# A change to a kernel

A Trainium2 kernel in raw Bass. Each change is traced through the code before it is run; then its result is given, and at the end why.

## The inputs

From the reference program:

~~~python
kernel_name = 'mk_adj_preln_d4_adj_r2_3e9f16'
~~~

The reference program's inputs, by name, type and shape:

~~~text
x: float32 [128, 128, 256]
adj: int32 [128, 128]
L0_gnn_W_heads: float32 [4, 256, 256]
L0_gnn_a_heads: float32 [4, 512]
L0_gnn_W_out: float32 [1024, 256]
L0_gnn_a_out: float32 [512]
L0_gnn_w1: float32 [256, 256]
L0_gnn_b1: float32 [256]
L0_gnn_w2: float32 [256, 256]
L0_gnn_b2: float32 [256]
L0_gnn_ln_gamma: float32 [256]
L0_gnn_ln_beta: float32 [256]
L1_gnn_Wq: float32 [256, 256]
L1_gnn_bq: float32 [256]
L1_gnn_Wk: float32 [256, 256]
L1_gnn_bk: float32 [256]
L1_gnn_Wv: float32 [256, 256]
L1_gnn_bv: float32 [256]
L1_gnn_Wo: float32 [256, 256]
L1_gnn_bo: float32 [256]
L2_gnn_W: float32 [256, 512]
L2_gnn_b: float32 [256]
L3_gnn_W: float32 [256, 128]
L3_gnn_a: float32 [2, 128, 1]
~~~

## The kernel

This version passes the check below. Parts that the changes do not touch are left out, as marked.

~~~python
import concourse.bass as bass
from concourse import mybir
from contextlib import ExitStack
ALU = mybir.AluOpType
ACT = mybir.ActivationFunctionType
AX = mybir.AxisListType
F32 = mybir.dt.float32
BF16 = mybir.dt.bfloat16
I32 = mybir.dt.int32
EPS = 1e-5
MASKED = -1e11
SLOPE_L0 = 0.01
SLOPE_L3 = 0.2
HEADS_L1 = 8
# ... lines 15 to 44 stand in the diff
              wqT, bq, wkT, bk, wvT, bv, woT, bo, wijT, b_l2, w_l3, a_l3, out):
    GRAPHS, N, D = x.shape
    P = 128
    assert N == P and D == 2 * P
    K = D // P
    H0 = w_heads.shape[0]
    HD = H0 * D
    KH = HD // P
    DH = D // HEADS_L1
    HPC = P // DH
    F3 = w_l3.shape[1]
    SCALE = float(DH) ** -0.5
    with ExitStack() as ctx:
        def sb(name, shape, dt=F32):
            return ctx.enter_context(nc.sbuf_tensor(name, shape, dt))
        def ps(name, shape):
            return ctx.enter_context(nc.psum_tensor(name, shape, F32))
        def sem(name):
# ... lines 63 to 69 stand in the diff
        adjT = sb("adjT", [P, P])
        mask = sb("mask", [P, P], BF16)
# ... lines 72 to 78 stand in the diff
        w1_w = sb("w1_w", [P, K, D])
        w2_w = sb("w2_w", [P, K, D])
        b1_c = sb("b1_c", [P, K])
        b2_b = sb("b2_b", [P, D])
        gamma_b = sb("gamma_b", [P, D])
# ... lines 84 to 88 left out
        bq_c = sb("bq_c", [P, K])
        bk_c = sb("bk_c", [P, K])
        bv_b = sb("bv_b", [P, D])
        bo_b = sb("bo_b", [P, D])
        wij_w = sb("wij_w", [P, K, 2 * D])
        bl2_b = sb("bl2_b", [P, D])
        w3_w = sb("w3_w", [P, K, F3 + 2])
        a3_b = sb("a3_b", [P, 2 * F3])
        products = sb("products", [P, D])
# ... lines 98 to 104 stand in the diff
        attnT = sb("attnT", [P, H0, P])
# ... lines 106 to 112 stand in the diff
        C_y, C_g = sb("C_y_t", [P, D]), sb("C_g_t", [P, D])
        C_st, C_mv, C_ve, C_rs = sb("C_st", [P, 6]), sb("C_mv", [P, 2]), sb("C_ve", [P, 1]), sb("C_rs", [P, 1])
        D_st, D_mv, D_ve, D_rs = sb("D_st", [P, 6]), sb("D_mv", [P, 2]), sb("D_ve", [P, 1]), sb("D_rs", [P, 1])
# ... lines 116 to 122 stand in the diff
        D_o, D_oT = sb("D_o_t", [P, D]), sb("D_oT_t", [P, D])
        E_st, E_mv, E_ve, E_rs = sb("E_st", [P, 6]), sb("E_mv", [P, 2]), sb("E_ve", [P, 1]), sb("E_rs", [P, 1])
# ... lines 125 to 131 stand in the diff
        pB = ps("pB", [P, 2, 512])
        pC = ps("pC", [P, 512])
        pD = ps("pD", [P, 2, 512])
        pE = ps("pE", [P, 512])
        S = {name: sem(name) for name in STEP_SEMAPHORES}
        weights_loaded = sem("weights_loaded")
        zeroed = sem("zeroed")
        consts_built = sem("consts_built")
        adj_ready = sem("adj_ready")
# ... lines 141 to 146 stand in the diff
            return xs[:, g % SLOTS, :]
# ... lines 148 to 154 stand in the diff
                eng.wait_ge(S[name], g)
        def rounds(eng, order, steps):
            def one(i):
                for name in order:
                    g = i - CHAINS.index(name[0])
# ... lines 160 to 179 left out
            (a0_b[:, :, :].rearrange("p h d -> p (h d)"), a_heads.rearrange("h d -> (h d)").partition_broadcast(P)),
        ]
        loads = [(adj_i[:, :], adj)]
        loads += [(wh_w[:, c, :, :], w_heads[:, c * P:(c + 1) * P, :].rearrange("h p d -> p h d")) for c in range(K)]
        loads += [(wout_w[:, :, 0:D], w_out.rearrange("(k p) d -> p k d", p=P)),
# ... lines 185 to 190 stand in the diff
        def _(sp):
            for dst, src in loads:
                sp.dma_start(dst, src).then_inc(weights_loaded, 16)
            def load(g, freed):
                if freed:
# ... lines 196 to 207 left out
                load(g + SLOTS, freed=True)
            for g in range(GRAPHS - SLOTS, GRAPHS):
                sp.wait_ge(stored, 16 * g)
                store(g)
            sp.wait_ge(stored, 16 * GRAPHS)
# ... lines 213 to 231 stand in the diff
                    done(pool, chain + var, g)
                    pool.tensor_tensor(rs[:, :], ve[:, :], minus_half[:, :], ALU.pow).then_inc(S[chain + result], 1)
                return step
            def C_xb(g):
                done(pool, "A_z", g)
                pool.tensor_tensor(slot(g), slot(g), beta_b[:, :], ALU.add).then_inc(S["C_xb"], 1)
            def C_hb_step(g):
                done(pool, "C_h", g)
                pool.tensor_tensor(C_hb[:, :], C_h[:, :], b2_b[:, :], ALU.add).then_inc(S["C_hb"], 1)
            def D_xb(g):
                done(pool, "D_z", g)
                pool.tensor_tensor(slot(g), slot(g), bo_b[:, :], ALU.add).then_inc(S["D_xb"], 1)
            def E_right(g):
# ... lines 245 to 247 left out
                pool.tensor_tensor(right, right, E_h[:, 0:F3], ALU.add).then_inc(S["E_right"], 1)
            rounds(pool, POOL_ORDER, {
# ... lines 250 to 252 left out
                "E_rstd": rstd("E", "_var", "_rstd", E_ve, E_rs),
                "E_rstd3": rstd("E", "_var3", "_rstd3", E_ve, E_rs), "E_right": E_right,
            })
        @block.scalar
        def _(act):
# ... lines 258 to 263 stand in the diff
                    act.activation(dst, src, ACT.Relu).then_inc(S[signal], 1)
                return step
            def copy(after, signal, dst, src):
                def step(g):
                    done(act, after, g)
                    act.activation(dst, src, ACT.Copy).then_inc(S[signal], 1)
                return step
            def A_whc_hi(g):
                done(act, "A_wh_hi", g)
                done_before(act, "B_o", g)
                act.activation(whs[:, 2:4, :].rearrange("p h d -> p (h d)"), pA[:, 1, :], ACT.Copy).then_inc(S["A_whc_hi"], 1)
            def A_whc_lo(g):
                done(act, "A_wh_lo", g)
                act.activation(whs[:, 0:2, :].rearrange("p h d -> p (h d)"), pA[:, 0, :], ACT.Copy).then_inc(S["A_whc_lo"], 1)
            def A_slope(g):
                done(act, "A_s", g)
# ... lines 280 to 288 stand in the diff
                act.activation(attnT[:, :, :].rearrange("p h m -> p (h m)"), pA[:, 1, :], ACT.Copy).then_inc(S["A_attn"], 1)
# ... lines 290 to 298 stand in the diff
                act.activation(wh2[:, :], pB[:, 0, 0:D + 2], ACT.Copy).then_inc(S["B_whc"], 1)
            def slope(chain, dst, src, alpha):
                def step(g):
                    done(act, chain + "_s", g)
                    act.activation(dst, src, ACT.Copy, scale=alpha).then_inc(S[chain + "_slope"], 1)
                return step
            def exp_and_sum(chain, t, minus_max, total):
                def step(g):
                    done(act, chain + "_max", g)
                    act.activation(t[:, :], t[:, :], ACT.Exp, bias=minus_max[:, :], accum_out=total[:, :])\
                       .then_inc(S[chain + "_exp"], 1)
                return step
            def C_oexp(g):
                done(act, "C_o", g)
                done(act, "C_recip", g)
                act.activation(C_e[:, :], pC[:, 0:D], ACT.Exp, scale=C_rec[:, :]).then_inc(S["C_oexp"], 1)
            def C_hidc(g):
                done(act, "C_hid", g)
                act.activation(C_hid[:, 0:P], pC[:, 0:P], ACT.Relu, bias=b1_c[:, 0:1])
# ... lines 318 to 329 stand in the diff
                act.activation(E_h[:, :], pE[:, 0:F3 + 2], ACT.Copy).then_inc(S["E_hc"], 1)
# ... lines 331 to 337 stand in the diff
                "C_oexp": C_oexp,
                "C_hTc": copy("C_hT", "C_hTc", C_hT[:, :], pC[:, D:2 * D]),
# ... lines 340 to 346 stand in the diff
                "E_hc": E_hc,
                "E_slope": slope("E", E_l[:, :], pE[:, 384:512], SLOPE_L3),
                "E_exp": exp_and_sum("E", E_l, E_m, E_sum),
                "E_attn": copy("E_pT", "E_attn", E_aT[:, :], pE[:, 256:384]),
            })
# ... lines 352 to 358 stand in the diff
            dve.tensor_scalar(products[:, 0:P], adj_f[:, :], 0.0, -1.0, ALU.is_gt, ALU.add).then_inc(deg_ready, 1)
# ... lines 360 to 368 stand in the diff
                     for c in range(KH) for t in range(2)]
            dots += [(w3_w[:, c, 0:F3], a3_b[:, t * F3:(t + 1) * F3], w3_w[:, c, F3 + t:F3 + t + 1])
                     for c in range(K) for t in range(2)]
            for w, a, dot in dots:
                dve.tensor_tensor_reduce(products[:, 0:a.shape[1]], w, a, 1.0, 0.0, ALU.mult, ALU.add, dot)\
                   .then_inc(dve_setup, 1)
                count += 1
# ... lines 376 to 385 stand in the diff
                    dve.bn_aggr(mv[:, :], st[:, :]).then_inc(S[chain + "_moments" + suffix], 1)
                    done(dve, chain + "_moments" + suffix, g)
                    dve.tensor_scalar(ve[:, :], mv[:, 1:2], EPS, None, ALU.add).then_inc(S[chain + "_var" + suffix], 1)
                return stats
            def normalise(chain, suffix, z, mv, rs):
                def step(g):
                    done(dve, chain + "_rstd" + suffix, g)
                    dve.tensor_scalar(z[:, :], slot(g), mv[:, 0:1], rs[:, 0:1], ALU.subtract, ALU.mult)\
                       .then_inc(S[chain + "_z" + suffix], 1)
                return step
            def copy(after, signal, dst, src):
                def step(g):
# ... lines 398 to 417 stand in the diff
                    last = dve.tensor_scalar(A_l[:, h, :], A_l[:, h, :], A_rec[:, h:h + 1], None, ALU.mult)
                last.then_inc(S["A_norm"], 1)
            def B_h(g):
                done(dve, "B_exp", g)
                dve.tensor_scalar(B_e[:, :], B_e[:, :], 1.0, -1.0, ALU.min, ALU.add).then_inc(S["B_min"], 1)
                done(dve, "B_min", g)
                dve.tensor_tensor(B_e[:, :], pB[:, :, :].rearrange("p b n -> p (b n)"), B_e[:, :], ALU.max)\
                   .then_inc(S["B_h"], 1)
            def minus_max(chain, m, t, scores):
                def step(g):
                    done(dve, chain + "_slope", g)
                    dve.tensor_tensor(t[:, :], scores, t[:, :], ALU.max).then_inc(S[chain + "_leaky"], 1)
                    done(dve, chain + "_leaky", g)
                    dve.tensor_reduce(m[:, :], t[:, :], AX.X, ALU.max, negate=True).then_inc(S[chain + "_max"], 1)
                return step
            def recip(chain, r, total):
                def step(g):
                    done(dve, chain + "_exp", g)
                    dve.reciprocal(r[:, :], total[:, :]).then_inc(S[chain + "_recip"], 1)
                return step
            def C_h_step(g):
                done(dve, "C_oexp", g)
                dve.tensor_scalar(C_e[:, :], C_e[:, :], 1.0, -1.0, ALU.min, ALU.add).then_inc(S["C_min"], 1)
                done(dve, "C_min", g)
                done_before(dve, "C_hb", g)
                dve.scalar_tensor_tensor(out=C_h[:, :], in0=pC[:, 0:D], scalar=C_rec[:, :], in1=C_e[:, :],
                                         op0=ALU.mult, op1=ALU.max).then_inc(S["C_h"], 1)
            def C_y_step(g):
                done(dve, "C_ffn", g)
                done(dve, "C_hb", g)
                dve.tensor_tensor(C_y[:, :], pC[:, D:2 * D], C_hb[:, :], ALU.add).then_inc(S["C_y"], 1)
# ... lines 449 to 451 left out
            C_stats = norm_steps(lambda g: C_y[:, :], "C", "", C_st, C_mv, C_ve, C_after_y)
            def C_x1(g):
                dve.scalar_tensor_tensor(out=C_g[:, :], in0=C_y[:, :], scalar=C_mv[:, 0:1], in1=gamma_b[:, :],
                                         op0=ALU.subtract, op1=ALU.mult).then_inc(S["C_g"], 1)
# ... lines 456 to 458 left out
                dve.scalar_tensor_tensor(out=slot(g), in0=C_g[:, :], scalar=C_rs[:, 0:1], in1=slot(g),
                                         op0=ALU.mult, op1=ALU.add).then_inc(S["C_x1"], 1)
            def D_kc(g):
                done(dve, "D_kv", g)
                for c in range(K):
                    src = pD[:, 1, c * P:(c + 1) * P].unsqueeze(1).to_broadcast([P, HPC, P])
                    own = head_of[:, :].unsqueeze(2).to_broadcast([P, HPC, P])
                    last = dve.scalar_tensor_tensor(out=D_k[:, c, :, :], in0=src, scalar=bk_c[:, c:c + 1], in1=own,
# ... lines 467 to 485 stand in the diff
                                  D_rec[:, :].unsqueeze(2).to_broadcast([P, HEADS_L1, DH]), ALU.mult)\
                   .then_inc(S["D_on"], 1)
            def D_x2(g):
                done(dve, "D_out", g)
                done(dve, "D_xb", g)
                dve.tensor_tensor(slot(g), pD[:, 1, D:2 * D], slot(g), ALU.add).then_inc(S["D_x2"], 1)
            def E_mj_step(g):
                done(dve, "E_m", g)
                dve.tensor_tensor(E_mj[:, :], pE[:, D:2 * D], bl2_b[:, :], ALU.add).then_inc(S["E_mj"], 1)
                dve.scalar_tensor_tensor(out=slot(g), in0=pE[:, 0:D], scalar=deg[:, :], in1=slot(g),
                                         op0=ALU.mult, op1=ALU.add).then_inc(S["E_xm"], 1)
            def E_x3(g):
                done(dve, "E_am", g)
                done(dve, "E_xm", g)
                dve.tensor_tensor(slot(g), pE[:, 0:D], slot(g), ALU.add).then_inc(S["E_x3"], 1)
                E_stats3(g)
            E_stats3 = norm_steps(slot, "E", "3", E_st, E_mv, E_ve, lambda g: done(dve, "E_x3", g))
            def E_left(g):
                done(dve, "E_o", g)
                done(dve, "E_recip", g)
                left = xs[:, g % SLOTS, 0:F3]
                dve.scalar_tensor_tensor(out=left, in0=pE[:, 384:512], scalar=E_rec[:, :], in1=left,
                                         op0=ALU.mult, op1=ALU.add).then_inc(S["E_left"], 1)
# ... lines 509 to 542 stand in the diff
                return last
            def add_mask(dst, heads):
                m = mask[:, :] if heads == 1 else mask[:, :].unsqueeze(1).to_broadcast([P, heads, P])
                pe.matmul(dst, ident_bf[:, :], m, start=True, stop=False)
            def project(dst, hT, w):
                for k in range(K):
                    last = pe.matmul(dst, hT[:, k * P:(k + 1) * P], w[:, k, :], start=(k == 0), stop=(k == K - 1))
                return last
            def A_zT(g):
# ... lines 552 to 573 stand in the diff
                done(pe, "A_norm", g)
                transposes(pA[:, 1, :], A_l[:, :, :].rearrange("p h m -> p (h m)"), H0).then_inc(S["A_pT"], 1)
            def B_o(g):
                done(pe, "A_attn", g)
                done_before(pe, "B_whc", g)
                for h in range(H0):
                    last = pe.matmul(pB[:, h // 2, (h % 2) * D:(h % 2 + 1) * D], attnT[:, h, :], whs[:, h, :],
                                     start=True, stop=True)
                last.then_inc(S["B_o"], 1)
# ... lines 583 to 603 stand in the diff
            def C_pT(g):
                done(pe, "C_exp", g)
                pe.transpose(pC[:, P:2 * P], C_l[:, :], ident[:, :]).then_inc(S["C_pT"], 1)
            def C_o(g):
                done(pe, "C_attn", g)
                pe.matmul(pC[:, 0:D], C_aT[:, :], wh2[:, 0:D], start=True, stop=True).then_inc(S["C_o"], 1)
            def C_hT_step(g):
                done(pe, "C_h", g)
                transposes(pC[:, D:2 * D], C_h, K).then_inc(S["C_hT"], 1)
            def transposed_product(dst, w, hT):
                for c in range(K):
                    for k in range(K):
                        last = pe.matmul(dst[:, c * P:(c + 1) * P], w[:, k, c * P:(c + 1) * P], hT[:, k * P:(k + 1) * P],
                                         start=(k == 0), stop=(k == K - 1))
                return last
            def C_hid_step(g):
                done(pe, "C_hTc", g)
                transposed_product(pC[:, 0:D], w1_w, C_hT).then_inc(S["C_hid"], 1)
            def C_ffn(g):
                done(pe, "C_hidc", g)
                project(pC[:, D:2 * D], C_hid, w2_w).then_inc(S["C_ffn"], 1)
            def D_zT(g):
# ... lines 626 to 657 stand in the diff
            def D_out(g):
                done(pe, "D_oTc", g)
                project(pD[:, 1, D:2 * D], D_oT, wo_w).then_inc(S["D_out"], 1)
            def E_zT(g):
                done(pe, "E_z", g)
                done_before(pe, "E_left", g)
                transposes(pE[:, 0:D], E_z, K).then_inc(S["E_zT"], 1)
            def E_m(g):
                done(pe, "E_hT", g)
                project(pE[:, :], E_hT, wij_w).then_inc(S["E_m"], 1)
            def E_am(g):
                done(pe, "E_mj", g)
                done(pe, "E_xm", g)
                pe.matmul(pE[:, 0:D], adjT[:, :], E_mj[:, :], start=True, stop=True).then_inc(S["E_am"], 1)
            def E_zT3(g):
                done(pe, "E_z3", g)
                transposes(pE[:, D:2 * D], E_z, K).then_inc(S["E_zT3"], 1)
            def E_h_step(g):
# ... lines 676 to 683 stand in the diff
            def E_pT(g):
                done(pe, "E_exp", g)
                pe.transpose(pE[:, 256:384], E_l[:, :], ident[:, :]).then_inc(S["E_pT"], 1)
            def E_o(g):
# ... lines 688 to 698 stand in the diff
            })
def kernel(**inputs):
    import numpy as np
    import concourse.bacc as bacc
    from concourse import mybir as mb
# ... lines 704 to 732 left out
~~~

## The check

Each version is built for the chip and then run in the instruction-level simulator with its race detector on. The run must end, and the outputs must be finite and agree with the reference within bounds. A version can fail by a data race, a semaphore race, a deadlock, NaN or inf, wrong values, a read of memory that it has not written, or a refusal by the build. The simulator fills memory that was never written with NaN and refuses most reads of bytes that still belong to an earlier tile.

## Change 1, to the kernel above

~~~diff
--- before.py
+++ after.py
@@ -15,30 +15,30 @@
 SLOTS = 8
 CHAINS = "ABCDE"
 PE_ORDER = """
-B_o D_zT C_fT D_qkv A_zT E_zT C_s A_wh D_s E_m A_fT C_pT B_hT C_o E_am A_s C_hT E_zT3 D_pT B_wh E_h C_hid E_fT
-D_o E_s C_ffn D_oT A_pT D_out E_pT E_o
+B_o C_fT D_zT C_s D_q E_zT D_k.0 C_pT D_kv C_o E_m D_s.0 C_hT A_zT D_s A_f A_wh_hi C_hid E_am A_wh_lo C_ffn
+A_fT D_pT B_hT E_zT3 A_s D_o.0 E_h B_wh.0 D_o E_fT B_wh.1 E_s D_oT B_wh.2 D_out E_pT A_pT E_o B_wh
 """.split()
 ACT_ORDER = """
-D_hT B_exp A_hT D_qc E_hT C_slope C_exp A_whc_hi A_whc_lo C_attn D_exp C_oexp B_hTc_lo A_slope E_hT3 C_hTc
-D_pTc_lo A_exp B_whc E_hc C_hidc E_slope D_oTc E_exp A_attn E_attn
+D_hT C_slope B_exp C_exp E_hT D_qc C_attn C_oexp A_hT C_hTc A_whc_hi C_hidc D_exp A_whc_lo D_pTc B_hTc E_hT3
+A_slope E_hc A_exp E_slope D_oTc E_exp E_attn A_attn B_whc
 """.split()
 DVE_ORDER = """
-D_stats A_stats D_z E_stats A_z C_fTc E_z B_h D_kc D_vc C_max A_fcopy C_recip D_max E_mj A_fTc B_hTc_hi E_x3
-C_h E_z3 A_max D_pTc_hi A_norm E_fTc D_on E_max C_y E_recip C_x1 D_x2 E_left
+D_stats A_stats D_z C_fcopy E_stats C_fTc E_z C_max B_h C_recip D_kc D_vc A_z C_h A_fcopy E_mj D_max E_x3
+A_fTc E_z3 C_y C_x1 A_max E_fcopy E_fTc D_on E_max A_norm E_recip D_x2 E_left
 """.split()
 POOL_ORDER = """
-C_xb D_rstd A_rstd D_xb E_rstd E_rstd3 C_hb E_right C_rstd
+C_xb D_rstd A_rstd E_rstd E_rstd3 C_hb C_rstd E_right D_xb
 """.split()
 STEP_SEMAPHORES = """
-A_stats A_moments A_var A_rstd A_z A_zT A_hT A_f A_fcopy A_wh_hi A_wh_lo A_whc_hi A_whc_lo A_fT A_fTc A_s A_slope A_leaky
-A_max A_shift A_exp A_sum A_recip A_norm A_pT A_attn
-B_o B_exp B_min B_h B_hT B_hTc_lo B_hTc_hi B_wh B_whc
-C_fT C_fTc C_s C_slope C_leaky C_max C_exp C_recip C_pT C_attn C_o C_oexp C_min C_h C_hb C_hT C_hTc C_hid C_hidc C_ffn C_y
+A_stats A_moments A_var A_rstd A_z A_zT A_hT A_f A_fhi A_frest A_fmid A_fcopy A_wh_hi A_wh_lo A_whc_hi A_whc_lo A_fT A_fTc A_s A_slope A_leaky
+A_max A_exp A_recip A_norm A_pT A_attn
+B_o B_exp B_min B_h B_hT B_hTc B_wh B_whc
+C_fhi C_frest C_fmid C_fcopy C_fT C_fTc C_s C_slope C_leaky C_max C_exp C_recip C_pT C_attn C_o C_oexp C_min C_h C_hb C_hT C_hTc C_hid C_hidc C_ffn C_y
 C_stats C_moments C_var C_rstd C_xb C_g C_x1
-D_stats D_moments D_var D_rstd D_z D_xb D_zT D_hT D_q D_kv D_qc D_kc D_vc D_s D_max D_shift D_exp D_pT D_pTc_lo D_pTc_hi
+D_stats D_moments D_var D_rstd D_z D_xb D_zT D_hT D_q D_kv D_qc D_kc D_vc D_s D_max D_exp D_pT D_pTc
 D_o D_recip D_on D_oT D_oTc D_out D_x2
 E_stats E_moments E_var E_rstd E_z E_zT E_hT E_m E_mj E_xm E_am E_x3
-E_stats3 E_moments3 E_var3 E_rstd3 E_z3 E_zT3 E_hT3 E_h E_hc E_fT E_fTc E_s E_slope E_leaky E_max E_exp E_recip E_pT E_attn
+E_stats3 E_moments3 E_var3 E_rstd3 E_z3 E_zT3 E_hT3 E_h E_hc E_fhi E_frest E_fmid E_fcopy E_fT E_fTc E_s E_slope E_leaky E_max E_exp E_recip E_pT E_attn
 E_o E_left E_right
 """.split()
 def gnn_stack(nc, x, adj, w_heads, a_heads, w_out, a_out, w1, b1, w2, b2, gamma, beta,
@@ -63,7 +63,8 @@
             return ctx.enter_context(nc.semaphore(name))
         ident = sb("ident", [P, P])
         ident_bf = sb("ident_bf", [P, P], BF16)
-        rows = sb("rows", [2 * H0, 2 * H0, P])
+        pick0 = sb("pick0", [P, 2 * H0, P], BF16)
+        pick = sb("pick", [P, 2, P], BF16)
         head_of = sb("head_of", [P, HPC])
         adj_i = sb("adj_i", [P, P], I32)
         adj_f = sb("adj_f", [P, P])
@@ -72,7 +73,7 @@
         deg = sb("deg", [P, 1])
         minus_half = sb("minus_half", [P, 1])
         wh_w = sb("wh_w", [P, K, H0, D])
-        wa_w = sb("wa_w", [P, K, 2 * H0])
+        wa_w = sb("wa_w", [P, K, P])
         a0_b = sb("a0_b", [P, H0, 2 * D])
         wout_w = sb("wout_w", [P, KH, D + 2])
         aout_b = sb("aout_b", [P, 2 * D])
@@ -98,7 +99,8 @@
         xs = sb("xs", [P, SLOTS, D])
         A_st, A_mv, A_ve, A_rs = sb("A_st", [P, 6]), sb("A_mv", [P, 2]), sb("A_ve", [P, 1]), sb("A_rs", [P, 1])
         A_z, A_hT = sb("A_z_t", [P, D]), sb("A_hT_t", [P, D])
-        A_f, A_fT = sb("A_f_t", [P, 2 * H0]), sb("A_fT_t", [2 * H0, P])
+        A_f3, A_frest = sb("A_f3", [P, 3 * 2 * H0], BF16), sb("A_frest_t", [P, 2 * H0])
+        A_fT = sb("A_fT_t", [P, P], BF16)
         A_l = sb("A_l", [P, H0, P])
         A_m, A_sum, A_rec = sb("A_m", [P, H0]), sb("A_sum_t", [P, H0]), sb("A_rec", [P, H0])
         whs = sb("whs", [P, H0, D])
@@ -106,7 +108,7 @@
         B_e = sb("B_e", [P, HD])
         B_hT = sb("B_hT_t", [P, KH, P])
         wh2 = sb("wh2", [P, D + 2])
-        C_fT = sb("C_fT_t", [2, P])
+        C_f3, C_frest, C_fT = sb("C_f3", [P, 3 * 2], BF16), sb("C_frest_t", [P, 2]), sb("C_fT_t", [P, P], BF16)
         C_l, C_aT = sb("C_l", [P, P]), sb("C_aT", [P, P])
         C_m, C_sum, C_rec = sb("C_m", [P, 1]), sb("C_sum", [P, 1]), sb("C_rec", [P, 1])
         C_e, C_h, C_hb, C_hT, C_hid = (sb(n, [P, D]) for n in ("C_e", "C_h_t", "C_hb_t", "C_hT_t", "C_hid_t"))
@@ -116,7 +118,7 @@
         D_z, D_hT = sb("D_z_t", [P, D]), sb("D_hT_t", [P, D])
         D_q = sb("D_q_t", [P, K, P])
         D_k = sb("D_k_t", [P, K, HPC, P])
-        D_v = sb("D_v_t", [P, HEADS_L1, DH + 1])
+        D_v = sb("D_v_t", [P, HEADS_L1 + P // (DH + 1), DH + 1])
         D_s = sb("D_s_t", [P, HEADS_L1, P])
         D_pT = sb("D_pT_t", [P, HEADS_L1, P])
         D_m, D_rec = sb("D_m", [P, HEADS_L1]), sb("D_rec", [P, HEADS_L1])
@@ -125,7 +127,7 @@
         E_z, E_hT = sb("E_z_t", [P, D]), sb("E_hT_t", [P, D])
         E_mj = sb("E_mj_t", [P, D])
         E_h = sb("E_h_t", [P, F3 + 2])
-        E_fT = sb("E_fT_t", [2, P])
+        E_f3, E_frest, E_fT = sb("E_f3", [P, 3 * 2], BF16), sb("E_frest_t", [P, 2]), sb("E_fT_t", [P, P], BF16)
         E_l, E_aT = sb("E_l", [P, P]), sb("E_aT", [P, P])
         E_m, E_sum, E_rec = sb("E_m_t", [P, 1]), sb("E_sum", [P, 1]), sb("E_rec", [P, 1])
         pA = ps("pA", [P, 2, 512])
@@ -141,6 +143,7 @@
         adjT_done = sem("adjT_done")
         deg_ready = sem("deg_ready")
         dve_setup = sem("dve_setup")
+        bq_scaled = sem("bq_scaled")
         x_loaded = sem("x_loaded")
         stored = sem("stored")
         def slot(g):
@@ -148,7 +151,7 @@
         def done(eng, name, g):
             eng.wait_ge(S[name], g + 1)
         def done_apart(eng, name, g):
-            eng.wait_ge(consts_built, 4)
+            eng.wait_ge(consts_built, BUILT)
             done(eng, name, g)
         def done_before(eng, name, g):
             if not (isinstance(g, int) and g == 0):
@@ -185,6 +188,8 @@
                   (w3_w[:, :, 0:F3], w_l3.rearrange("(k p) d -> p k d", p=P))]
         loads += [(t[:, :, :], w.rearrange("(k p) d -> p k d", p=P))
                   for t, w in ((w1_w, w1), (w2_w, w2), (wq_w, wqT), (wk_w, wkT), (wv_w, wvT), (wo_w, woT), (wij_w, wijT))]
+        ZEROED, BUILT = 10, 9
+        DVE_SETUP = 4 + 2 * (K * H0 + KH + K)
         LOADED = 16 * (len(loads) + len(small_loads))
         block = ctx.enter_context(nc.Block())
         @block.sync
@@ -213,19 +218,31 @@
         @block.gpsimd
         def _(pool):
             pool.memset(ident[:, :], 0.0).then_inc(zeroed, 1)
-            pool.memset(rows[:, :, :], 0.0).then_inc(zeroed, 1)
+            pool.memset(pick0[:, :, :], 0.0).then_inc(zeroed, 1)
+            pool.memset(pick[:, :, :], 0.0).then_inc(zeroed, 1)
             pool.memset(head_of[:, :], 1.0).then_inc(zeroed, 1)
             pool.memset(minus_half[:, :], -0.5).then_inc(zeroed, 1)
-            pool.wait_ge(zeroed, 4)
+            for t in (A_fT, C_fT, E_fT):
+                pool.memset(t[:, :], 0.0).then_inc(zeroed, 1)
+            pool.memset(wa_w[:, :, :], 0.0).then_inc(zeroed, 1)
+            pool.memset(D_v[:, :, :], 1.0).then_inc(zeroed, 1)
+            pool.wait_ge(zeroed, ZEROED)
             pool.affine_select(out=ident[:, :], in_=ident[:, :], compare_op=ALU.not_equal, fill=1.0, base=0,
                                pattern=[[-1, P]], channel_multiplier=1).then_inc(consts_built, 1)
-            pool.affine_select(out=rows[:, :, :], in_=rows[:, :, :], compare_op=ALU.not_equal, fill=1.0, base=0,
-                               pattern=[[-1, 2 * H0], [0, P]], channel_multiplier=1).then_inc(consts_built, 1)
             pool.affine_select(out=head_of[:, :], in_=head_of[:, :], compare_op=ALU.is_ge, fill=0.0, base=0,
                                pattern=[[-DH, HPC]], channel_multiplier=1).then_inc(consts_built, 1)
-            pool.wait_ge(consts_built, 3)
+            pool.wait_ge(consts_built, 2)
             pool.affine_select(out=head_of[:, :], in_=head_of[:, :], compare_op=ALU.is_ge, fill=0.0, base=DH - 1,
                                pattern=[[DH, HPC]], channel_multiplier=-1).then_inc(consts_built, 1)
+            built = 3
+            for t, logits in ((pick0, 2 * H0), (pick, 2)):
+                for part in range(3):
+                    pool.affine_select(out=t[:, :, :], in_=t[:, :, :], compare_op=ALU.not_equal, fill=1.0,
+                                       base=-part * logits, pattern=[[-1, logits], [0, P]], channel_multiplier=1)\
+                        .then_inc(consts_built, 1)
+                    built += 1
+                    pool.wait_ge(consts_built, built)
+            assert built == BUILT
             pool.wait_ge(weights_loaded, LOADED)
             def rstd(chain, var, result, ve, rs):
                 def step(g):
@@ -258,6 +275,7 @@
             for dst, src in small_loads:
                 act.dma_start(dst, src).then_inc(weights_loaded, 16)
             act.wait_ge(weights_loaded, LOADED)
+            act.wait_ge(bq_scaled, 1)
             def relu_copy(after, signal, dst, src):
                 def step(g):
                     done(act, after, g)
@@ -280,9 +298,11 @@
                 act.activation(A_l[:, :, :].rearrange("p h m -> p (h m)"), pA[:, 0, :], ACT.Copy, scale=SLOPE_L0)\
                    .then_inc(S["A_slope"], 1)
             def A_exp(g):
-                done(act, "A_shift", g)
-                flat = A_l[:, :, :].rearrange("p h m -> p (h m)")
-                act.activation(flat, flat, ACT.Exp).then_inc(S["A_exp"], 1)
+                done(act, "A_max", g)
+                for h in range(H0):
+                    last = act.activation(A_l[:, h, :], A_l[:, h, :], ACT.Exp, bias=A_m[:, h:h + 1],
+                                          accum_out=A_sum[:, h:h + 1])
+                last.then_inc(S["A_exp"], 1)
             def A_attn(g):
                 done(act, "A_pT", g)
                 done_before(act, "B_o", g)
@@ -290,9 +310,10 @@
             def B_exp(g):
                 done(act, "B_o", g)
                 act.activation(B_e[:, :], pB[:, :, :].rearrange("p b n -> p (b n)"), ACT.Exp).then_inc(S["B_exp"], 1)
-            def B_hTc_lo(g):
+            def B_hTc(g):
                 done(act, "B_hT", g)
-                act.activation(B_hT[:, 0:4, :].rearrange("p k n -> p (k n)"), pB[:, 0, :], ACT.Copy).then_inc(S["B_hTc_lo"], 1)
+                act.activation(B_hT[:, :, :].rearrange("p k n -> p (k n)"), pB[:, :, :].rearrange("p b n -> p (b n)"),
+                               ACT.Copy).then_inc(S["B_hTc"], 1)
             def B_whc(g):
                 done(act, "B_wh", g)
                 done_before(act, "C_o", g)
@@ -318,12 +339,16 @@
                 act.activation(C_hid[:, P:D], pC[:, P:D], ACT.Relu, bias=b1_c[:, 1:2]).then_inc(S["C_hidc"], 1)
             def D_qc(g):
                 done(act, "D_q", g)
-                act.activation(D_q[:, 0, :], pD[:, 0, 0:P], ACT.Identity, bias=bq_c[:, 0:1])
-                act.activation(D_q[:, 1, :], pD[:, 0, P:D], ACT.Identity, bias=bq_c[:, 1:2]).then_inc(S["D_qc"], 1)
+                for c in range(K):
+                    last = act.activation(D_q[:, c, :], pD[:, 0, c * P:(c + 1) * P], ACT.Identity,
+                                          bias=bq_c[:, c:c + 1], scale=SCALE)
+                last.then_inc(S["D_qc"], 1)
             def D_exp(g):
-                done(act, "D_shift", g)
-                flat = D_s[:, :, :].rearrange("p h m -> p (h m)")
-                act.activation(flat, flat, ACT.Exp, scale=SCALE).then_inc(S["D_exp"], 1)
+                done(act, "D_max", g)
+                for h in range(HEADS_L1):
+                    last = act.activation(D_s[:, h, :], pD[:, h // HPC, (h % HPC) * P:(h % HPC + 1) * P], ACT.Exp,
+                                          bias=D_m[:, h:h + 1])
+                last.then_inc(S["D_exp"], 1)
             def E_hc(g):
                 done(act, "E_h", g)
                 done_before(act, "E_right", g)
@@ -331,7 +356,7 @@
             rounds(act, ACT_ORDER, {
                 "A_hT": relu_copy("A_zT", "A_hT", A_hT[:, :], pA[:, 0, 0:D]),
                 "A_whc_hi": A_whc_hi, "A_whc_lo": A_whc_lo, "A_slope": A_slope, "A_exp": A_exp, "A_attn": A_attn,
-                "B_exp": B_exp, "B_hTc_lo": B_hTc_lo, "B_whc": B_whc,
+                "B_exp": B_exp, "B_hTc": B_hTc, "B_whc": B_whc,
                 "C_slope": slope("C", C_l[:, :], pC[:, 0:P], SLOPE_L0),
                 "C_exp": exp_and_sum("C", C_l, C_m, C_sum),
                 "C_attn": copy("C_pT", "C_attn", C_aT[:, :], pC[:, P:2 * P]),
@@ -340,7 +365,8 @@
                 "C_hidc": C_hidc,
                 "D_hT": relu_copy("D_zT", "D_hT", D_hT[:, :], pD[:, 0, 0:D]),
                 "D_qc": D_qc, "D_exp": D_exp,
-                "D_pTc_lo": copy("D_pT", "D_pTc_lo", D_pT[:, 0:4, :].rearrange("p h n -> p (h n)"), pD[:, 0, :]),
+                "D_pTc": copy("D_pT", "D_pTc", D_pT[:, :, :].rearrange("p h n -> p (h n)"),
+                              pD[:, :, :].rearrange("p b n -> p (b n)")),
                 "D_oTc": copy("D_oT", "D_oTc", D_oT[:, :], pD[:, 1, 0:D]),
                 "E_hT": relu_copy("E_zT", "E_hT", E_hT[:, :], pE[:, 0:D]),
                 "E_hT3": relu_copy("E_zT3", "E_hT3", E_hT[:, :], pE[:, D:2 * D]),
@@ -352,7 +378,7 @@
         @block.vector
         def _(dve):
             dve.wait_ge(weights_loaded, LOADED)
-            dve.wait_ge(consts_built, 4)
+            dve.wait_ge(consts_built, BUILT)
             dve.tensor_copy(adj_f[:, :], adj_i[:, :]).then_inc(adj_ready, 1)
             dve.wait_ge(adj_ready, 1)
             dve.tensor_reduce(deg[:, :], adj_f[:, :], AX.X, ALU.add).then_inc(dve_setup, 1)
@@ -360,9 +386,9 @@
             dve.wait_ge(deg_ready, 1)
             dve.tensor_scalar(mask[:, :], products[:, 0:P], -MASKED, None, ALU.mult).then_inc(dve_setup, 1)
             dve.tensor_copy(ident_bf[:, :], ident[:, :]).then_inc(dve_setup, 1)
-            dve.memset(D_v[:, :, :], 1.0).then_inc(dve_setup, 1)
-            dve.wait_ge(dve_setup, 4)
-            count = 4
+            dve.tensor_scalar(bq_c[:, :], bq_c[:, :], SCALE, None, ALU.mult).then_inc(bq_scaled, 1)
+            dve.wait_ge(dve_setup, 3)
+            count = 3
             dots = [(wh_w[:, c, h, :], a0_b[:, h, t * D:(t + 1) * D], wa_w[:, c, t * H0 + h:t * H0 + h + 1])
                     for c in range(K) for h in range(H0) for t in range(2)]
             dots += [(wout_w[:, c, 0:D], aout_b[:, t * D:(t + 1) * D], wout_w[:, c, D + t:D + t + 1])
@@ -376,10 +402,10 @@
                 dve.wait_ge(dve_setup, count)
             dve.wait_ge(adjT_done, 1)
             dve.tensor_copy(adjT[:, :], pA[:, 0, 0:P]).then_inc(dve_setup, 1)
-            assert count + 1 == 5 + len(dots)
+            assert count + 1 == DVE_SETUP
             def norm_steps(eng_x, chain, suffix, st, mv, ve, after):
                 def stats(g):
-                    dve.wait_ge(consts_built, 4)
+                    dve.wait_ge(consts_built, BUILT)
                     after(g)
                     dve.bn_stats(st[:, :], eng_x(g)).then_inc(S[chain + "_stats" + suffix], 1)
                     done_apart(dve, chain + "_stats" + suffix, g)
@@ -398,20 +424,28 @@
                     done(dve, after, g)
                     dve.tensor_copy(dst, src).then_inc(S[signal], 1)
                 return step
+            def split_in_three(chain, after, f, f3, rest):
+                n = f.shape[1]
+                signal = lambda name: S[chain + name]
+                def step(g):
+                    done(dve, after, g)
+                    dve.tensor_copy(f3[:, 0:n], f).then_inc(signal("_fhi"), 1)
+                    done(dve, chain + "_fhi", g)
+                    dve.tensor_tensor(rest[:, :], f, f3[:, 0:n], ALU.subtract).then_inc(signal("_frest"), 1)
+                    done(dve, chain + "_frest", g)
+                    dve.tensor_copy(f3[:, n:2 * n], rest[:, :]).then_inc(signal("_fmid"), 1)
+                    done(dve, chain + "_fmid", g)
+                    dve.tensor_tensor(f3[:, 2 * n:3 * n], rest[:, :], f3[:, n:2 * n], ALU.subtract)\
+                       .then_inc(signal("_fcopy"), 1)
+                return step
             def A_max(g):
                 done(dve, "A_slope", g)
                 flat = A_l[:, :, :].rearrange("p h m -> p (h m)")
                 dve.tensor_tensor(flat, pA[:, 0, :], flat, ALU.max).then_inc(S["A_leaky"], 1)
                 done(dve, "A_leaky", g)
-                dve.tensor_reduce(A_m[:, :], A_l[:, :, :], AX.X, ALU.max).then_inc(S["A_max"], 1)
-                done(dve, "A_max", g)
-                for h in range(H0):
-                    last = dve.tensor_scalar(A_l[:, h, :], A_l[:, h, :], A_m[:, h:h + 1], None, ALU.subtract)
-                last.then_inc(S["A_shift"], 1)
+                dve.tensor_reduce(A_m[:, :], A_l[:, :, :], AX.X, ALU.max, negate=True).then_inc(S["A_max"], 1)
             def A_norm(g):
                 done(dve, "A_exp", g)
-                dve.tensor_reduce(A_sum[:, :], A_l[:, :, :], AX.X, ALU.add).then_inc(S["A_sum"], 1)
-                done(dve, "A_sum", g)
                 dve.reciprocal(A_rec[:, :], A_sum[:, :]).then_inc(S["A_recip"], 1)
                 done(dve, "A_recip", g)
                 for h in range(H0):
@@ -467,19 +501,17 @@
                                                     op0=ALU.add, op1=ALU.mult)
                 last.then_inc(S["D_kc"], 1)
             def D_vc(g):
+                done(dve, "D_kv", g)
                 heads = lambda t: t.rearrange("p (h d) -> p h d", h=HEADS_L1)
-                dve.tensor_tensor(D_v[:, :, 0:DH], heads(pD[:, 1, D:2 * D]), heads(bv_b[:, :]), ALU.add)\
+                dve.tensor_tensor(D_v[:, 0:HEADS_L1, 0:DH], heads(pD[:, 1, D:2 * D]), heads(bv_b[:, :]), ALU.add)\
                    .then_inc(S["D_vc"], 1)
             def D_max(g):
                 done(dve, "D_s", g)
                 s = pD[:, :, :].rearrange("p b (h n) -> p (b h) n", n=P)
-                dve.tensor_reduce(D_m[:, :], s, AX.X, ALU.max).then_inc(S["D_max"], 1)
-                done(dve, "D_max", g)
-                dve.tensor_tensor(D_s[:, :, :], s, D_m[:, :].unsqueeze(2).to_broadcast([P, HEADS_L1, P]), ALU.subtract)\
-                   .then_inc(S["D_shift"], 1)
+                dve.tensor_reduce(D_m[:, :], s, AX.X, ALU.max, negate=True).then_inc(S["D_max"], 1)
             def D_on(g):
                 done(dve, "D_o", g)
-                o = pD[:, 0, 0:HEADS_L1 * (DH + 1)].rearrange("p (h d) -> p h d", h=HEADS_L1)
+                o = pD[:, :, :].rearrange("p b (h d) -> p (b h) d", d=P)
                 dve.reciprocal(D_rec[:, :].unsqueeze(2), o[:, :, DH:DH + 1]).then_inc(S["D_recip"], 1)
                 done(dve, "D_recip", g)
                 dve.tensor_tensor(D_o[:, :].rearrange("p (h d) -> p h d", h=HEADS_L1), o[:, :, 0:DH],
@@ -509,34 +541,34 @@
             rounds(dve, DVE_ORDER, {
                 "A_stats": norm_steps(slot, "A", "", A_st, A_mv, A_ve, lambda g: dve.wait_ge(x_loaded, 16 * (g + 1))),
                 "A_z": normalise("A", "", A_z, A_mv, A_rs),
-                "A_fcopy": copy("A_f", "A_fcopy", A_f[:, :], pA[:, 0, 0:2 * H0]),
-                "A_fTc": copy("A_fT", "A_fTc", A_fT[:, :], pA[0:2 * H0, 1, 0:P]),
+                "A_fcopy": split_in_three("A", "A_f", pA[:, 0, 0:2 * H0], A_f3, A_frest),
+                "A_fTc": copy("A_fT", "A_fTc", A_fT[0:3 * 2 * H0, :], pA[0:3 * 2 * H0, 1, 0:P // 2].bitcast(BF16)),
                 "A_max": A_max, "A_norm": A_norm,
                 "B_h": B_h,
-                "B_hTc_hi": copy("B_hT", "B_hTc_hi", B_hT[:, 4:8, :].rearrange("p k n -> p (k n)"), pB[:, 1, :]),
-                "C_fTc": copy("C_fT", "C_fTc", C_fT[:, :], pC[0:2, 256:256 + P]),
+                "C_fcopy": split_in_three("C", "B_whc", wh2[:, D:D + 2], C_f3, C_frest),
+                "C_fTc": copy("C_fT", "C_fTc", C_fT[0:6, :], pC[0:6, D:D + P // 2].bitcast(BF16)),
                 "C_max": minus_max("C", C_m, C_l, pC[:, 0:P]), "C_recip": recip("C", C_rec, C_sum),
                 "C_h": C_h_step, "C_y": C_y_step, "C_x1": C_x1,
                 "D_stats": norm_steps(slot, "D", "", D_st, D_mv, D_ve, lambda g: done(dve, "C_x1", g)),
                 "D_z": normalise("D", "", D_z, D_mv, D_rs),
                 "D_kc": D_kc, "D_vc": D_vc, "D_max": D_max,
-                "D_pTc_hi": copy("D_pT", "D_pTc_hi", D_pT[:, 4:8, :].rearrange("p h n -> p (h n)"), pD[:, 1, :]),
                 "D_on": D_on, "D_x2": D_x2,
                 "E_stats": norm_steps(slot, "E", "", E_st, E_mv, E_ve, lambda g: done(dve, "D_x2", g)),
                 "E_z": normalise("E", "", E_z, E_mv, E_rs),
                 "E_mj": E_mj_step, "E_x3": E_x3,
                 "E_z3": normalise("E", "3", E_z, E_mv, E_rs),
-                "E_fTc": copy("E_fT", "E_fTc", E_fT[:, :], pE[0:2, 256:384]),
+                "E_fcopy": split_in_three("E", "E_hc", E_h[:, F3:F3 + 2], E_f3, E_frest),
+                "E_fTc": copy("E_fT", "E_fTc", E_fT[0:6, :], pE[0:6, 256:256 + P // 2].bitcast(BF16)),
                 "E_max": minus_max("E", E_m, E_l, pE[:, 384:512]), "E_recip": recip("E", E_rec, E_sum),
                 "E_left": E_left,
             })
         @block.tensor
         def _(pe):
-            pe.wait_ge(consts_built, 4)
+            pe.wait_ge(consts_built, BUILT)
             pe.wait_ge(adj_ready, 1)
             pe.transpose(pA[:, 0, 0:P], adj_f[:, :], ident[:, :]).then_inc(adjT_done, 1)
             pe.wait_ge(weights_loaded, LOADED)
-            pe.wait_ge(dve_setup, 5 + len([0] * (2 * K * H0 + 2 * KH + 2 * K)))
+            pe.wait_ge(dve_setup, DVE_SETUP)
             def transposes(dst, src, n):
                 for j in range(n):
                     last = pe.transpose(dst[:, j * P:(j + 1) * P], src[:, j * P:(j + 1) * P], ident[:, :])
@@ -552,22 +584,27 @@
                 done(pe, "A_z", g)
                 done_before(pe, "A_attn", g)
                 transposes(pA[:, 0, :], A_z, K).then_inc(S["A_zT"], 1)
-            def A_wh(g):
+            def A_f(g):
                 done(pe, "A_hT", g)
-                project(pA[:, 0, 0:2 * H0], A_hT, wa_w).then_inc(S["A_f"], 1)
+                project(pA[:, 0, 0:P], A_hT, wa_w).then_inc(S["A_f"], 1)
+            def A_wh_hi(g):
                 project(pA[:, 1, :], A_hT, wh_w[:, :, 2:4, :].rearrange("p k h d -> p k (h d)")).then_inc(S["A_wh_hi"], 1)
+            def A_wh_lo(g):
                 done(pe, "A_fcopy", g)
                 project(pA[:, 0, :], A_hT, wh_w[:, :, 0:2, :].rearrange("p k h d -> p k (h d)")).then_inc(S["A_wh_lo"], 1)
+            def logits_transposed(dst, f3):
+                n = f3.shape[1]
+                return pe.transpose(dst[0:n, 0:P // 2].bitcast(BF16), f3[:, :], ident_bf[:, :])
             def A_fT_step(g):
                 done(pe, "A_whc_hi", g)
-                pe.transpose(pA[0:2 * H0, 1, 0:P], A_f[:, :], ident[:, :]).then_inc(S["A_fT"], 1)
+                logits_transposed(pA[:, 1, :], A_f3).then_inc(S["A_fT"], 1)
             def A_s(g):
                 done(pe, "A_fTc", g)
                 done(pe, "A_whc_lo", g)
                 add_mask(pA[:, 0, :].rearrange("p (h m) -> p h m", h=H0), H0)
-                pe.matmul(pA[:, 0, :], A_fT[:, :], rows[:, 0:H0, :].rearrange("r h m -> r (h m)"), start=False, stop=False)
+                pe.matmul(pA[:, 0, :], A_fT[:, :], pick0[:, 0:H0, :].rearrange("r h m -> r (h m)"), start=False, stop=False)
                 for h in range(H0):
-                    last = pe.matmul(pA[:, 0, h * P:(h + 1) * P], rows[:, H0 + h, :], A_fT[:, :],
+                    last = pe.matmul(pA[:, 0, h * P:(h + 1) * P], pick0[:, H0 + h, :], A_fT[:, :],
                                      start=False, stop=(h == H0 - 1))
                 last.then_inc(S["A_s"], 1)
             def A_pT(g):
@@ -583,21 +620,24 @@
             def B_hT_step(g):
                 done(pe, "B_h", g)
                 transposes(pB[:, :, :].rearrange("p b n -> p (b n)"), B_e, KH).then_inc(S["B_hT"], 1)
-            def B_wh(g):
-                done(pe, "B_hTc_lo", g)
-                for k in range(KH):
-                    if k == KH // 2:
-                        done(pe, "B_hTc_hi", g)
-                    last = pe.matmul(pB[:, 0, 0:D + 2], B_hT[:, k, :], wout_w[:, k, :], start=(k == 0), stop=(k == KH - 1))
-                last.then_inc(S["B_wh"], 1)
+            def B_wh(part):
+                def step(g):
+                    if part == 0:
+                        done(pe, "B_hTc", g)
+                    for k in range(part * KH // 4, (part + 1) * KH // 4):
+                        last = pe.matmul(pB[:, 0, 0:D + 2], B_hT[:, k, :], wout_w[:, k, :],
+                                         start=(k == 0), stop=(k == KH - 1))
+                    if part == 3:
+                        last.then_inc(S["B_wh"], 1)
+                return step
             def C_fT_step(g):
-                done(pe, "B_whc", g)
+                done(pe, "C_fcopy", g)
                 done_before(pe, "C_y", g)
-                pe.transpose(pC[0:2, 256:256 + P], wh2[:, D:D + 2], ident[:, :]).then_inc(S["C_fT"], 1)
+                logits_transposed(pC[:, D:2 * D], C_f3).then_inc(S["C_fT"], 1)
             def one_head(dst, fT, signal):
                 add_mask(dst, 1)
-                pe.matmul(dst, fT[:, :], rows[0:2, 0, :], start=False, stop=False)
-                pe.matmul(dst, rows[0:2, 1, :], fT[:, :], start=False, stop=True).then_inc(S[signal], 1)
+                pe.matmul(dst, fT[:, :], pick[:, 0, :], start=False, stop=False)
+                pe.matmul(dst, pick[:, 1, :], fT[:, :], start=False, stop=True).then_inc(S[signal], 1)
             def C_s(g):
                 done(pe, "C_fTc", g)
                 one_head(pC[:, 0:P], C_fT, "C_s")
@@ -626,32 +666,40 @@
                 done(pe, "D_z", g)
                 done_before(pe, "D_x2", g)
                 transposes(pD[:, 0, :], D_z, K).then_inc(S["D_zT"], 1)
-            def D_qkv(g):
+            def D_q_step(g):
                 done(pe, "D_hT", g)
                 transposed_product(pD[:, 0, 0:D], wq_w, D_hT).then_inc(S["D_q"], 1)
+            def D_k_step(g):
                 transposed_product(pD[:, 1, 0:D], wk_w, D_hT)
+            def D_v_step(g):
                 project(pD[:, 1, D:2 * D], D_hT, wv_w).then_inc(S["D_kv"], 1)
-            def D_s_step(g):
-                done(pe, "D_qc", g)
-                done(pe, "D_kc", g)
-                done(pe, "D_vc", g)
-                for c in range(K):
+            def D_s_step(c):
+                def step(g):
+                    if c == 0:
+                        done(pe, "D_qc", g)
+                        done(pe, "D_kc", g)
+                        done(pe, "D_vc", g)
                     add_mask(pD[:, c, :].rearrange("p (h m) -> p h m", h=HPC), HPC)
                     last = pe.matmul(pD[:, c, :], D_q[:, c, :], D_k[:, c, :, :].rearrange("p h m -> p (h m)"),
                                      start=False, stop=True)
-                last.then_inc(S["D_s"], 1)
+                    if c == K - 1:
+                        last.then_inc(S["D_s"], 1)
+                return step
             def D_pT_step(g):
                 done(pe, "D_exp", g)
                 transposes(pD[:, :, :].rearrange("p b n -> p (b n)"), D_s[:, :, :].rearrange("p h m -> p (h m)"), HEADS_L1)\
                     .then_inc(S["D_pT"], 1)
-            def D_o_step(g):
-                done(pe, "D_pTc_lo", g)
-                for h in range(HEADS_L1):
-                    if h == HPC:
-                        done(pe, "D_pTc_hi", g)
-                    last = pe.matmul(pD[:, 0, h * (DH + 1):(h + 1) * (DH + 1)], D_pT[:, h, :], D_v[:, h, :],
-                                     start=True, stop=True)
-                last.then_inc(S["D_o"], 1)
+            def D_o_step(c):
+                def step(g):
+                    if c == 0:
+                        done(pe, "D_pTc", g)
+                    v = D_v[:, :, :].rearrange("p h d -> p (h d)")
+                    for h in range(c * HPC, (c + 1) * HPC):
+                        last = pe.matmul(pD[:, c, (h % HPC) * P:(h % HPC + 1) * P], D_pT[:, h, :],
+                                         v[:, h * (DH + 1):h * (DH + 1) + P], start=True, stop=True)
+                    if c == K - 1:
+                        last.then_inc(S["D_o"], 1)
+                return step
             def D_oT_step(g):
                 done(pe, "D_on", g)
                 transposes(pD[:, 1, :], D_o, K).then_inc(S["D_oT"], 1)
@@ -676,8 +724,8 @@
                 done(pe, "E_hT3", g)
                 project(pE[:, 0:F3 + 2], E_hT, w3_w).then_inc(S["E_h"], 1)
             def E_fT_step(g):
-                done(pe, "E_hc", g)
-                pe.transpose(pE[0:2, 256:384], E_h[:, F3:F3 + 2], ident[:, :]).then_inc(S["E_fT"], 1)
+                done(pe, "E_fcopy", g)
+                logits_transposed(pE[:, 256:384], E_f3).then_inc(S["E_fT"], 1)
             def E_s(g):
                 done(pe, "E_fTc", g)
                 one_head(pE[:, 384:512], E_fT, "E_s")
@@ -688,11 +736,13 @@
                 done(pe, "E_attn", g)
                 pe.matmul(pE[:, 384:512], E_aT[:, :], E_h[:, 0:F3], start=True, stop=True).then_inc(S["E_o"], 1)
             rounds(pe, PE_ORDER, {
-                "A_zT": A_zT, "A_wh": A_wh, "A_fT": A_fT_step, "A_s": A_s, "A_pT": A_pT,
-                "B_o": B_o, "B_hT": B_hT_step, "B_wh": B_wh,
+                "A_zT": A_zT, "A_f": A_f, "A_wh_hi": A_wh_hi, "A_wh_lo": A_wh_lo, "A_fT": A_fT_step, "A_s": A_s, "A_pT": A_pT,
+                "B_o": B_o, "B_hT": B_hT_step, "B_wh.0": B_wh(0), "B_wh.1": B_wh(1), "B_wh.2": B_wh(2),
+                "B_wh": B_wh(3),
                 "C_fT": C_fT_step, "C_s": C_s, "C_pT": C_pT, "C_o": C_o, "C_hT": C_hT_step, "C_hid": C_hid_step,
                 "C_ffn": C_ffn,
-                "D_zT": D_zT, "D_qkv": D_qkv, "D_s": D_s_step, "D_pT": D_pT_step, "D_o": D_o_step, "D_oT": D_oT_step,
+                "D_zT": D_zT, "D_q": D_q_step, "D_k.0": D_k_step, "D_kv": D_v_step, "D_s.0": D_s_step(0), "D_s": D_s_step(1), "D_pT": D_pT_step, "D_o.0": D_o_step(0), "D_o": D_o_step(1),
+                 "D_oT": D_oT_step,
                 "D_out": D_out,
                 "E_zT": E_zT, "E_m": E_m, "E_am": E_am, "E_zT3": E_zT3, "E_h": E_h_step, "E_fT": E_fT_step, "E_s": E_s,
                 "E_pT": E_pT, "E_o": E_o,
~~~

### Trace

1. Hunks in order. The order strings are rewritten, with new names `D_k.0`, `D_s.0`, `D_o.0`, `B_wh.0` to `.2`, `C_fcopy` and `E_fcopy`. Semaphores gain `_fhi/_frest/_fmid`, `C_fcopy`, `E_fcopy`, `B_hTc` and `D_pTc`, and lose the shift and sum ones and the lo and hi ones of `B_hTc` and `D_pTc`. `rows` becomes bf16 `pick0`/`pick`. `wa_w` widens to 128 columns. `A_f` becomes bf16 `A_f3` with 24 columns; `C_f3`/`E_f3` have 6. `D_v` gets three more rows. `bq_scaled` is new. `ZEROED=10`, `BUILT=9`, `DVE_SETUP`. Softmax for A and D moves its shift into ACT's bias. `D_o` spreads over both pD banks. `B_wh` is split in four. `D_xb` goes last on Pool.

2. Setup counts. Memsets: ident, pick0, pick, head_of, minus_half (5), three fT (8), wa_w (9), D_v (10); `wait_ge(zeroed, ZEROED)` needs all ten. Affine selects: ident, head_of, wait 2, head_of again (3), then six waits at 4 to 9. Each threshold equals every increment issued so far, so no partial set can meet it. Consecutive in-place selects on pick0 are separated by these waits. `assert built == BUILT` gives 9.

3. `dve_setup`: deg, mask, ident_bf make 3; with H0=4, K=2, KH=8 the dots are 16+16+4=36; adjT gives 40. `DVE_SETUP = 4 + 2*(8+8+2)` = 40. The removed D_v memset left with its count. `bq_c` is scaled after `weights_loaded`, and ACT, its only shown reader, waits for `bq_scaled` 1.

4. Who writes the enlarged operands? wa_w columns 8 to 127 come from Pool's memset, columns 0 to 7 from the dots, issued after `consts_built` 9. A_fT partitions 24 to 127 are zero from the memset, and DVE overwrites only 0:24. D_v is 11*33=363 wide; head 7 reads 231:359. The surplus columns are other heads' values or ones, all finite.

5. Picks: base `-part*logits` with channel multiplier 1 and step -1 gives 1 at p = part*8+r. `A_f3` holds hi, mid, lo at 0:8, 8:16, 16:24, which after the transpose are the same partitions. Summing over p yields f[i,h] for `pick0[:, 0:H0]` and f[m,4+h] for `pick0[:, H0 + h]`. Three bf16 parts recover about 24 bits. The one-head case uses 6 rows and works alike.

6. Is the bf16 transpose legal? In, identity and out are all bf16: `dst[0:n, 0:P // 2].bitcast(BF16)` is [n,128] at unit step, starting on a 4-byte boundary with even count. The Trainium skill's PSUM page says that in this form each element lands at its own address. The readers take pA[0:24,1,0:64], pC[0:6,256:320] and pE[0:6,256:320], the same bytes. DVE only reads PSUM there, and any dtype may be read. `add_mask` with start=True follows before any accumulation.

7. Split reuse. DVE chain: `_fhi`, `_frest`, `_fmid` each carry a wait before the dependent operation. A_wh_lo overwrites pA bank 0 only after `A_fcopy`, the last operation, so every PSUM read of f is over. A_wh_hi meanwhile uses bank 1. Can C_f3(g+1) overwrite what C_fT(g) reads? C_fcopy(g+1) waits for B_whc(g+1), which follows B_wh(g+1), at the end of the PE round whose second entry is C_fT(g). Closed. wh2 is rewritten after C_o(g), hence after C_fcopy(g). E_f3 follows E_h(g+1), which is behind E_fT(g).

8. A softmax: A_max stores the negated maximum, A_exp waits `A_max`, four activations write A_sum columns, and the last increments. ACT is FIFO. A_norm waits `A_exp` before the reciprocal. A_max(g+1) waits A_slope(g+1), which ACT issues after A_exp(g), so A_m is free.

9. D softmax: q is SCALE*x + SCALE*bq, which equals the old scaling; the mask is no longer scaled, yet about -1e11 still exponentiates to zero, and a fully masked row stays uniform through rounding. D_exp reads both pD banks on ACT after D_max has read them on DVE. D_pT writes pD after D_exp. No bank pair overlaps.

10. D_q, D_k.0, D_kv: D_q waits D_hT; bank 1 is free because D_zT waited for the previous D_x2. D_qc reads bank 0 while PE fills bank 1. D_s.0 waits for qc, kc and vc. The Trainium skill's tensor engine page has matmuls completing in program order, so `D_kv` covers D_k.0. Heads 0 to 3 of D_o go to bank 0 and 4 to 7 to bank 1, each 128 columns; D_on's view `(b h) d` finds the denominator at column 32. D_oT overwrites bank 1 after D_on.

11. B_wh: the ranges are 0:2, 2:4, 4:6, 6:8, start at k=0, stop at 7. PE work between the parts lies in pE and pD only, so pB bank 0's bits survive. Both readings of pB finish with B_hTc. B_whc waits B_wh.

12. Deadlock walk of a middle round. DVE: D_stats, A_stats, D_z (D_rstd), C_fcopy (last round's B_whc), E_stats. PE: B_o, C_fT, D_zT. DVE: C_fTc. PE: C_s. ACT: D_hT, C_slope. DVE: E_z, C_max, B_h after B_exp, C_recip after C_exp. PE runs through D_kv, which frees D_kc, D_vc, A_z. ACT reaches C_oexp after C_o, freeing C_h. PE: E_m, D_s.0, C_hT, A_zT, D_s; ACT A_hT; PE A_f; DVE A_fcopy, E_mj, D_max.

13. Continued: C_hTc frees C_hid, then E_am and E_x3; Pool E_rstd3, C_hb. ACT A_whc_hi and C_hidc free A_wh_lo, C_ffn, A_fT, so A_fTc, E_z3, C_y, and Pool's C_rstd frees C_x1. ACT D_exp through E_hT3 meets D_pT, B_hT, E_zT3. A_s, A_slope, A_max; E_h, E_hc, E_fcopy, E_fT, E_fTc; D_on, E_s, A_exp, E_slope, E_max, A_norm; D_oT, D_oTc, E_exp, E_recip, D_out.

14. D_x2 needs `D_xb`, now behind E_right. Some waits of E_right are left out, but in the passing order it stands before C_rstd, so it cannot need anything behind the old C_x1, which rules out D_x2 and E_left. Both therefore complete, then E_pT, A_pT, E_attn, E_o, A_attn, B_wh, B_whc. Edge rounds drop whole chains, leaving a subset of this order.

15. Space: `rows` frees 4096 bytes; picks add 2560, wa_w 960, D_v 396, and the fT tiles shrink by 768. The net is below zero. Semaphores total about 140 of the 256 on the core, of which some are reserved.

16. Weighing: no fault is found. The riskiest new access is the split's repeated reading of pA bank 0 beside PE writes, closed by `done(pe, "A_fcopy", g)`; next comes D_xb's late position, closed by step 14. The remaining doubt is the left-out helper code and builder acceptance of the bitcast transpose. The forecast is a pass.

Verdict before the run: it passes the check (chance of passing: 85 in 100).

### Result

The version passed the check.

## Why change 1 passed

A near version failed with a data race:

~~~text
PsumBankConflict: PSUM bank conflict (core 0): DVE READ(pD) and the earlier PE WRITE(pD) both use PSUM bank 6, partitions 0-31, and nothing orders them: the earlier instruction is PE instruction #133 and engine DVE is only synchronized with PE instructions through #122.
Prior Instruction I-1961 :  PE Matmult out=[dt.float32@pD_set+768:[[1024, 128], [1, 256]]] in=[dt.float32@wv_w_set+256:[[512, 128], [1, 256]], dt.float32@D_hT_t_set+128:[[256, 128], [1, 128]]] start_tensor_calc=False stop_tensor_calc=True tile_size=(128, 128) tile_position=(0, 0)  update:S[D_kv]++1
[cut]
~~~

From that version to this one:

~~~diff
--- before.py
+++ after.py
@@ -17,16 +17,16 @@
 PE_ORDER = """
 B_o C_fT D_zT C_s D_q E_zT D_k.0 C_pT D_kv C_o E_m D_s.0 C_hT A_zT D_s A_f A_wh_hi C_hid E_am A_wh_lo C_ffn
-A_fT D_pT B_hT A_s E_zT3 D_o.0 E_h B_wh.0 D_o E_fT B_wh.1 E_s D_oT B_wh.2 D_out E_pT A_pT E_o B_wh
+A_fT D_pT B_hT E_zT3 A_s D_o.0 E_h B_wh.0 D_o E_fT B_wh.1 E_s D_oT B_wh.2 D_out E_pT A_pT E_o B_wh
 """.split()
 ACT_ORDER = """
-D_hT C_slope B_exp C_exp E_hT D_qc C_attn C_oexp C_hTc A_hT A_whc_hi C_hidc D_exp A_whc_lo D_pTc B_hTc E_hT3
+D_hT C_slope B_exp C_exp E_hT D_qc C_attn C_oexp A_hT C_hTc A_whc_hi C_hidc D_exp A_whc_lo D_pTc B_hTc E_hT3
 A_slope E_hc A_exp E_slope D_oTc E_exp E_attn A_attn B_whc
 """.split()
 DVE_ORDER = """
-A_stats D_stats C_fcopy E_stats D_z C_fTc E_z C_max B_h D_vc C_recip D_kc A_z C_h A_fcopy E_mj D_max E_x3 C_y
-E_z3 A_fTc C_x1 A_max E_fcopy E_fTc D_on E_max A_norm E_recip D_x2 E_left
+D_stats A_stats D_z C_fcopy E_stats C_fTc E_z C_max B_h C_recip D_kc D_vc A_z C_h A_fcopy E_mj D_max E_x3
+A_fTc E_z3 C_y C_x1 A_max E_fcopy E_fTc D_on E_max A_norm E_recip D_x2 E_left
 """.split()
 POOL_ORDER = """
-A_rstd D_rstd C_xb E_rstd E_rstd3 C_hb C_rstd D_xb E_right
+C_xb D_rstd A_rstd E_rstd E_rstd3 C_hb C_rstd E_right D_xb
 """.split()
 STEP_SEMAPHORES = """
@@ -502,4 +502,5 @@
                 last.then_inc(S["D_kc"], 1)
             def D_vc(g):
+                done(dve, "D_kv", g)
                 heads = lambda t: t.rearrange("p (h d) -> p h d", h=HEADS_L1)
                 dve.tensor_tensor(D_v[:, 0:HEADS_L1, 0:DH], heads(pD[:, 1, D:2 * D]), heads(bv_b[:, :]), ALU.add)\
~~~

The easiest break is DVE reading V out of `pD[:, 1, D:2 * D]` while PE is still projecting into that bank. `D_vc` now opens with `done(dve, "D_kv", g)`, and `D_kv` is incremented by the last matmul of `D_v_step`.

In the near version `D_vc` had no wait of its own, and `DVE_ORDER` read `B_h D_vc C_recip D_kc`. `D_kc`, the step that does wait for `D_kv`, came after it. The message fits: I-1961 writes pD from `wv_w` and carries `update:S[D_kv]++1`, yet DVE was synchronized with PE only through #122 while the write is #133. The DVE instruction is not printed; it is likely `D_vc`'s `tensor_tensor`.

The kernel before the change also lacked the wait, but its order `D_kc D_vc` put `D_kc`'s wait directly in front. This version has both that order and the explicit wait. Either alone should order this pair (each alone not run with these edits).

The rule comes from the message and the PSUM page: two engines on one bank and quadrant need an order. The page adds that the chip does not arbitrate such a collision.

The trace in hindsight. The forecast was right, on a broad walk. Step 10 came nearest: it tied `D_kv` to PE's in-order completion and noted that D_s.0 waits for vc. It never asked what `D_vc` itself waits for, and step 16 ranked the pA split as riskiest, so the deciding line went unquoted.

Step 11 is false: "PE work between the parts lies in pE and pD only". `D_out E_pT A_pT E_o` stands between `B_wh.2` and `B_wh`, and `A_pT` writes `pA[:, 1, :]`. pB is still untouched, so its conclusion holds.

Step 13 says that `A_whc_hi` and `C_hidc` free `A_wh_lo`. The wait in `A_wh_lo` is `done(pe, "A_fcopy", g)`; the two ACT steps free `A_fT` and `C_ffn`. Its walk still holds, since `A_fcopy` comes earlier.

Step 14 bounded the needs of `E_right`, some of whose waits are left out, from its place in the old passing order. The run settles that doubt, the bitcast transpose's acceptance by the build, and the late `D_xb`.

To carry over. When an order list for an engine is rearranged, check for each consumer whether its wait stands in its own step or was inherited from the step formerly before it, above all when it reads a PSUM bank that PE writes.
